# A change to a kernel

A Trainium2 kernel in Tile. Each change is traced through the code before it is run; then its result is given, and at the end why.

## The inputs

From the reference program:

~~~python
kernel_name = 'mk_seq_postln_d2_jaxref_r8_99eb1a'
~~~

The reference program's inputs, by name, type and shape:

~~~text
L0_attn_x: float32 [2, 1024, 128]
L0_attn_Wq: float32 [512, 128]
L0_attn_Wk: float32 [512, 128]
L0_attn_Wv: float32 [1024, 128]
L0_attn_Wg: float32 [1024, 128]
L0_attn_Wo: float32 [128, 1024]
L0_attn_gn_weight: float32 [1024]
L0_attn_gn_bias: float32 [1024]
L0_ffn_norm1_w: float32 [128]
L0_ffn_norm2_w: float32 [128]
L0_ffn_Wq: float32 [128, 128]
L0_ffn_Wdkv: float32 [64, 128]
L0_ffn_Wuk: float32 [128, 64]
L0_ffn_Wuv: float32 [128, 64]
L0_ffn_Wo: float32 [128, 128]
L0_ffn_ln_g: float32 [64]
L0_ffn_ln_b: float32 [64]
L0_ffn_gate_w: float32 [4, 128]
L0_ffn_gate_b: float32 [4]
L0_ffn_W1: float32 [4, 512, 128]
L0_ffn_b1: float32 [4, 512]
L0_ffn_W2: float32 [4, 128, 512]
L0_ffn_b2: float32 [4, 128]
L1_attn_Wq: float32 [128, 128]
L1_attn_bq: float32 [128]
L1_attn_Wk: float32 [128, 128]
L1_attn_bk: float32 [128]
L1_attn_Wv: float32 [128, 128]
L1_attn_bv: float32 [128]
L1_attn_Wo: float32 [128, 128]
L1_ffn_weight: float32 [128, 128]
~~~

## The kernel

This version passes the check below. Parts that the changes do not touch are left out, as marked.

~~~python
from contextlib import ExitStack
import concourse.bass as bass
import concourse.tile as tile
from concourse import mybir
from concourse.masks import make_causal_mask, make_identity
from concourse._compat import with_exitstack
F32 = mybir.dt.float32
AF = mybir.ActivationFunctionType
ALU = mybir.AluOpType
AX = mybir.AxisListType
PSUM = bass.MemoryType.PSUM
P = 128
B, T = 2, 1024
BT = 512
NB = T // BT
NC = BT // P
RH, RD, RV = 8, 64, 128
NG, GH, HD = 4, 4, 8
HW = 32
ONE, NEG0, NEG1 = 8, 9, 10
NE, FF = 4, 512
NF = FF // P
NEG = -1.0e9
NH = NG * GH
VW = HD + 1
VN = (NH - 1) * VW + HW
AHEAD = 11
def _columns(*parts):
    at, out = 0, {}
    for name, n in parts:
        out[name] = (at, n)
        at += n
    return out, at
R_CONST, R_CONST_N = _columns(
    ("cs", 2 * T), ("decay", RH * P), ("gq", RH // 2 * P), ("gk", RH), ("gc", RH // 2)
)
R_W, R_W_N = _columns(
    ("wq", 512), ("wqs", 512), ("wk", 512), ("wks", 512), ("wg", 1024), ("wv", 1024), ("wo", 1024)
)
COLS, COLS_N = _columns(
    ("gn_w", RH), ("gn_b", RH), ("norm1", 1), ("norm2", 1), ("ln_g", 1), ("ln_b", 1),
    ("b1", NE * NF), ("bq", NG), ("bk", NG),
    ("one", 1), ("q_first", 1), ("q_last", 1), ("k_first", 1), ("k_last", 1),
)
M_W, M_W_N = _columns(
    ("wq", 512), ("wqs", 512), ("wdkv", 64), ("wo", 128), ("gate", NE), ("w1", NE * FF), ("w2", NE * FF)
)
M_K, M_K_N = _columns(("wuk", 512), ("wuks", 512), ("wuv", 128))
L_W, L_W_N = _columns(("wq", 512), ("wk", 512), ("wv", 128), ("wo", 128), ("wt", 128))
ROWS, ROWS_N = _columns(("b2", NE * P), ("gate_b", NE), ("bv", P))
@with_exitstack
def block_kernel(
    ctx: ExitStack,
    tc: tile.TileContext,
    x: bass.AP,
    r_const: bass.AP,
    r_w: bass.AP,
    cols: bass.AP,
    m_const: bass.AP,
    m_w: bass.AP,
    m_k: bass.AP,
    l_w: bass.AP,
    rows: bass.AP,
    out: bass.AP,
):
    nc = tc.nc
# ... lines 67 to 80 stand in the diff
    make_identity(nc, ident)
    causal = const.tile([P, BT], F32, name="causal")
    nc.gpsimd.memset(causal, 0.0)
    make_causal_mask(nc, causal[:, BT - P :], mask_val=-1.0e30)
    nhalf = const.tile([P, 16], F32, name="nhalf")
    nc.gpsimd.memset(nhalf, -0.5)
    ones = const.tile([P, P], F32, name="ones")
    nc.gpsimd.memset(ones, 1.0)
    rank = const.tile([P, NE], F32, name="rank")
    for e in range(NE):
        nc.gpsimd.memset(rank[:, e : e + 1], float(NE - e))
    def dims(j):
        return slice(j * HW, j * HW + HD)
    def dense_rows(j):
        return slice(j * HD * NG, (j + 1) * HD * NG)
    cols_sb = const.tile([P, COLS_N], F32, name="cols_sb")
    nc.scalar.dma_start(out=cols_sb, in_=cols)
    def col(name, i=0, rows_=P):
        at, _ = COLS[name]
        return cols_sb[:rows_, at + i : at + i + 1]
    def rstd(var, n, eps, mult=1.0):
        r = small.tile([P, n], F32, tag=f"rstd{n}", name="rstd")
        nc.gpsimd.tensor_scalar(r, var, mult, eps, ALU.mult, ALU.add)
        nc.gpsimd.tensor_tensor(r, r, nhalf[:, :n], ALU.pow)
        return r
    def moments(parts):
        n = len(parts)
        st = small.tile([P, n, 6], F32, tag=f"st{n}", name="st")
        mv = small.tile([P, n, 2], F32, tag=f"mv{n}", name="mv")
        for i, part in enumerate(parts):
# ... lines 111 to 123 stand in the diff
        rpo = rc.enter_context(tc.tile_pool(name="rpo", bufs=2, space=PSUM))
        racc = rc.enter_context(tc.tile_pool(name="racc", bufs=1, space=PSUM))
        rconst = rc.enter_context(tc.tile_pool(name="rconst", bufs=1))
        two = rc.enter_context(tc.tile_pool(name="r2", bufs=2))
        x_sb = {}
        def load_x(m):
            t = two.tile([P, NC, P], F32, tag="x", name=f"x_{m}", bufs=3)
            nc.sync.dma_start(
                out=t, in_=x[m * BT : (m + 1) * BT, :].rearrange("(c p) d -> p c d", p=P)
            )
            x_sb[m] = t
        load_x(0)
        rw = {}
        for i, (name, (at, n)) in enumerate(R_W.items()):
            rw[name] = rconst.tile([P, n], F32, name=f"r_{name}")
            (nc.sync, nc.scalar)[i % 2].dma_start(out=rw[name], in_=r_w[:, at : at + n])
            if i == 1:
                cs = rconst.tile([P, 2, T], F32, name="r_cs")
                at, n = R_CONST["cs"]
                cs_in = r_const[:, at : at + n].rearrange("p (a t) -> p a t", a=2)
                nc.gpsimd.dma_start(out=cs[:, :, :P], in_=cs_in[:, :, :P])
                at = n
                rest = rconst.tile([P, R_CONST_N - n], F32, name="r_rest")
                nc.gpsimd.dma_start(out=rest, in_=r_const[:, at:])
                nc.gpsimd.dma_start(out=cs[:, :, P:], in_=cs_in[:, :, P:])
# ... lines 149 to 155 stand in the diff
        for j in range(GH):
            nc.sync.dma_start(
                out=mcs[dense_rows(j), :],
                in_=m_const[dims(j), :].unsqueeze(1).to_broadcast([HD, NG, 2 * T]),
            )
        mw = load(m_w, {n: M_W[n] for n in M_W if n not in ("w1", "w2")}, P, nc.sync, "m")
        mk = load(m_k, M_K, 64, nc.sync, "mk")
        lw = load(l_w, L_W, P, nc.sync, "l")
        bias = {}
        for name in ("bq", "bk"):
            at, _ = COLS[name]
            bias[name] = const.tile([P, 1], F32, name=f"dense_{name}")
            for j in range(GH):
                nc.sync.dma_start(out=bias[name][dense_rows(j), :], in_=cols[dims(j), at : at + NG])
        rowb = const.tile([P, ROWS_N], F32, name="rowb")
        nc.gpsimd.dma_start(out=rowb, in_=rows.partition_broadcast(P))
        def row(name):
            at, n = ROWS[name]
            return rowb[:, at : at + n]
        def dense_weights():
            for got, names, prefix in (
                (mw, ("wq", "wqs"), "m"), (mk, ("wuk", "wuks"), "m"), (lw, ("wq", "wk"), "l")
            ):
                for name in names:
                    full = got[name].rearrange("p (g j w) -> p j w g", j=GH, w=HW)
                    dense = const.tile([full.shape[0], P], F32, name=f"{prefix}_dense_{name}")
                    nc.gpsimd.tensor_copy(
                        dense.rearrange("p (j d g) -> p j d g", j=GH, d=HD), full[:, :, :HD, :]
                    )
                    got[name] = dense
        def const_of(name):
            at, n = R_CONST[name]
            at -= R_CONST["cs"][1]
            return rest[:, at : at + n]
# ... lines 190 to 193 left out
        wo = rw["wo"].rearrange("p (h f) -> p h f", h=RH)
        wv = rconst.tile([P, RH, RV], F32, name="r_wvc")
# ... lines 196 to 204 left out
        RG = RH // 2
# ... lines 206 to 211 left out
        xT, qT, kT, qd, sg, v, res, mv, pout, state, on = ({} for _ in range(11))
        def transpose_x(n):
# ... lines 214 to 216 left out
            tp = rbank("xT_ps")
# ... lines 218 to 220 left out
        def rotary(n, w, ws, dst, tag):
            pr = rwide("pr")
# ... lines 223 to 225 left out
            at = n % per_seq * P
            tt = two.tile([P, 2, RG, P], F32, tag="rope", name="rope")
# ... lines 228 to 230 left out
            dst[n] = two.tile([P, RG, P], F32, tag=tag, name=tag)
# ... lines 232 to 235 left out
        def gate(n):
            pg = rwide("pg")
# ... lines 238 to 241 left out
        def values(n):
            pv = rwide("pv")
# ... lines 244 to 252 left out
        def scores(n):
            psc = rwide("psc")
            for g in range(RG):
                for a in range(2):
                    rws = slice(a * RD, (a + 1) * RD)
# ... lines 258 to 264 left out
            if not opens(n):
                for g in range(RG):
                    for a in range(2):
                        rws = slice(a * RD, (a + 1) * RD)
# ... lines 269 to 308 left out
        def group_norm(n):
            sq = two.tile([P, 2, RG, P], F32, tag="sq", name="sq")
# ... lines 311 to 337 left out
        def output(n, og):
            py = rbank("py")
# ... lines 340 to 343 left out
            if c == 0:
                res[m] = two.tile([P, NC, P], F32, tag="res", name="res")
                mv[m] = small.tile([P, NC, 2], F32, tag="mv4", name="mv4")
# ... lines 347 to 358 left out
        with tc.manual_schedule():
# ... lines 360 to 364 left out
            gate(0)
# ... lines 366 to 368 left out
            for n in range(n_chunks + 1):
# ... lines 370 to 383 left out
                if nxt:
                    rotary(n + 1, "wq", "wqs", qT, "qT")
                if before:
                    affine(n - 1, pt, og, range(4, RH))
                    nc.vector.tensor_tensor(og, og, sg[n - 1], ALU.mult)
                if n + 2 < n_chunks:
                    transpose_x(n + 2)
                if nxt:
                    rotary(n + 1, "wk", "wks", kT, "kT")
                    decayed_q(n + 1)
                    gate(n + 1)
                if now:
                    normal(n, r)
                if block:
                    layer_norm(*block)
                    block = None
                if before:
                    block = output(n - 1, og)
                if nxt:
                    values(n + 1)
# ... lines 404 to 662 stand in the diff
            pg[:, : NC * NE].rearrange("p (c e) -> p c e", e=NE),
            row("gate_b").unsqueeze(1).to_broadcast([P, NC, NE]),
            ALU.add,
# ... lines 666 to 799 stand in the diff
    inv = (f4(1.0) / np.power(f4(10000.0), np.arange(half, dtype=f4) / f4(half))).astype(f4)
    ang = np.arange(n_pos, dtype=f4)[:, None] * inv[None, :]
    return np.cos(ang, dtype=f4), np.sin(ang, dtype=f4)
def _constants():
    import numpy as np
    f4 = np.float32
    c, s = _rotary(T, RD // 2)
    cs = np.zeros((2, RD // 32, 2, 32, T), f4)
    cs[0] = c.T
    cs[1, :, 0] = -s.T
# ... lines 810 to 814 left out
    scale = RD**-0.5
    decay = np.where(rel >= 0, gamma[:, None, None] ** np.maximum(rel, 0), 0.0) * scale
    decay = decay.reshape(RH // 2, 2, P, P).transpose(2, 1, 0, 3)
    gq = gamma[:, None] ** (n + 1.0) * scale
# ... lines 819 to 823 left out
    c, s = _rotary(T, HD // 2)
    m = np.zeros((2, GH, HW, T), f4)
    m[0, :, : HD // 2] = m[0, :, HD // 2 : HD] = c.T
    m[1, :, : HD // 2] = -s.T
    m[1, :, HD // 2 : HD] = s.T
    m_const = m.reshape(2, P, T).transpose(1, 0, 2).reshape(P, 2 * T)
    marks = np.zeros((GH, HW, 5), f4)
    marks[:, ONE, 0] = 1.0
    marks[:, NEG0, 1] = 1.0
    marks[:, NEG1, 2] = 1.0
    marks[:, NEG1, 3] = NEG * HD**0.5
    marks[:, NEG0, 4] = NEG * HD**0.5
    return r_const, m_const, marks.reshape(P, 5)
def _laid_out(i):
# ... lines 838 to 847 left out
        for name, (at, w) in pack.items():
# ... lines 849 to 860 left out
    m_w = joined(M_W, M_W_N, {
# ... lines 862 to 889 left out
def kernel(**inputs):
# ... lines 891 to 896 left out
    for name, a in laid.items():
        arrays[f"in_{name}"] = np.ascontiguousarray(a)
        args.append(nc.dram_tensor(f"in_{name}", a.shape, F32, kind="ExternalInput").ap())
    args.append(nc.dram_tensor("out_0", (B * T, P), F32, kind="ExternalOutput").ap())
# ... lines 901 to 904 left out
~~~

## The check

Each version is built for the chip and then run in the instruction-level simulator with its race detector on. The run must end, and the outputs must be finite and agree with the reference within bounds. A version can fail by a data race, a semaphore race, a deadlock, NaN or inf, wrong values, a read of memory that it has not written, or a refusal by the build. The simulator fills memory that was never written with NaN and refuses most reads of bytes that still belong to an earlier tile. Tile gives a tile its slot at its first write; tiles of one tag take their slots in the order in which the code first writes them, while other ready work may be reordered; a deadlock over slots is found when the kernel is built. The race detector takes semaphore waits and drains, with what follows from them, as order. Queue order serves between TensorE's matmuls and transposes, except in the row-tile case below; on another engine it does not order a compute instruction's write after an earlier compute instruction's read, whatever the distance. It also counts as data races, when nothing orders them, two engines on one PSUM bank and 32-partition quadrant, reads included; two matmuls from different row tiles of one tiling mode into one bank and quadrant; and two Pool instructions in which different Q7 cores both read or both write the same 16 partitions, the cores being counted from each operand's start partition. A wait on an engine's compute instruction covers its earlier compute instructions. Most reads of SBUF or PSUM bytes last written under another tensor's name are refused, padding included.

## Change 1, to the kernel above

~~~diff
--- before.py
+++ after.py
@@ -67,14 +67,6 @@
     const = ctx.enter_context(tc.tile_pool(name="const", bufs=1))
     keep = ctx.enter_context(tc.tile_pool(name="keep", bufs=1))
     small = ctx.enter_context(tc.tile_pool(name="small", bufs=4))
-    pools = {}
-    def open_banks(stack):
-        pools["ps"] = stack.enter_context(tc.tile_pool(name="ps", bufs=3, space=PSUM))
-        pools["po"] = stack.enter_context(tc.tile_pool(name="po", bufs=2, space=PSUM))
-    def wide(name):
-        return pools["ps"].tile([P, 2, BT], F32, tag="wide", name=name)
-    def bank(name):
-        return pools["po"].tile([P, BT], F32, tag="bank", name=name)
     def mm(o, lhsT, rhs, start=True, stop=True):
         nc.tensor.matmul(o, lhsT, rhs, start=start, stop=stop)
     ident = const.tile([P, P], F32, name="ident")
@@ -111,13 +103,6 @@
             nc.vector.bn_stats(st[:, i, :], part)
             nc.vector.bn_aggr(mv[:, i, :], st[:, i, :])
         return mv
-    def normalize(outs, parts, eps):
-        mv = moments(parts)
-        r = rstd(mv[:, :, 1], len(parts), eps)
-        for i, (o, part) in enumerate(zip(outs, parts)):
-            nc.vector.tensor_scalar(
-                o, part, mv[:, i, 0:1], r[:, i : i + 1], ALU.subtract, ALU.mult
-            )
     x1 = [[keep.tile([P, NC, P], F32, name=f"x1_{b}_{k}") for k in range(NB)] for b in range(B)]
     with ExitStack() as rc:
         rps = rc.enter_context(tc.tile_pool(name="rps", bufs=2, space=PSUM))
@@ -149,7 +134,8 @@
         def load(src, pack, n_rows, engine, prefix):
             got = {}
             for name, (at, n) in pack.items():
-                got[name] = const.tile([n_rows, n], F32, name=f"{prefix}_{name}")
+                pool = rconst if n == NH * HW else const
+                got[name] = pool.tile([n_rows, n], F32, name=f"{prefix}_{name}")
                 engine.dma_start(out=got[name], in_=src[:, at : at + n])
             return got
         mcs = const.tile([P, 2 * T], F32, name="mcs")
@@ -404,259 +390,149 @@
                 if n == 1:
                     dense_weights()
             layer_norm(*block)
+    x2 = x1
     late = ctx.enter_context(tc.tile_pool(name="late", bufs=1))
     for i, name in enumerate(("w1", "w2")):
         at, n = M_W[name]
         mw[name] = late.tile([P, n], F32, name=f"m_{name}")
-        (nc.sync, nc.scalar)[i].dma_start(out=mw[name], in_=m_w[:, at : at + n])
+    def load_experts():
+        for name in ("w1", "w2"):
+            at, n = M_W[name]
+            nc.sync.dma_start(out=mw[name], in_=m_w[:, at : at + n])
     v_aug = [late.tile([P, T // P, VN], F32, name=f"v_aug_{b}") for b in range(B)]
     def v_heads(b):
         return v_aug[b][:, :, : NH * VW].rearrange("p t (h w) -> p t h w", w=VW)
-    for b in range(B):
-        nc.gpsimd.memset(v_aug[b], 0.0)
-        nc.gpsimd.memset(v_heads(b)[:, :, :, HD : HD + 1], 1.0)
-    zeros = late.tile([P, T], F32, name="zeros")
-    nc.gpsimd.memset(zeros, 0.0)
-    m_pad = [late.tile([P, NC, GH, HW], F32, name=f"m_pad_{i}") for i in range(2)]
-    for t in m_pad:
-        nc.gpsimd.memset(t, 0.0)
+    qT = [late.tile([P, NG, T], F32, name=f"qT_{b}") for b in range(B)]
+    kT = [late.tile([P, NG, T], F32, name=f"kT_{b}") for b in range(B)]
+    m_pad = late.tile([P, NC, GH, HW], F32, name="m_pad")
     o_tok = [[late.tile([P, NC, P], F32, name=f"o_tok_{b}_{k}") for k in range(NB)] for b in range(B)]
-    x2 = [[late.tile([P, NC, P], F32, name=f"x2_{b}_{k}") for k in range(NB)] for b in range(B)]
+    w3 = late.tile([P, P], F32, name="w3")
+    sc3 = late.tile([P, 3], F32, name="sc3")
+    ring = ctx.enter_context(tc.tile_pool(name="ring", bufs=1, space=PSUM))
+    work = ctx.enter_context(tc.tile_pool(name="work", bufs=2))
+    jobs_sb = ctx.enter_context(tc.tile_pool(name="jobs", bufs=1))
+    turn = [0]
+    def slot(name):
+        turn[0] += 1
+        return ring.tile([P, BT], F32, tag=f"b{turn[0] % 8}", name=name)
+    def hrows(j):
+        return slice(j * HW, (j + 1) * HW)
+    def block_of(k):
+        return slice(k * BT, (k + 1) * BT)
+    def flat(t):
+        return t.rearrange("p c d -> p (c d)")
     def transposed(src, name):
-        tp = bank(name)
+        tp = slot(name)
         for c in range(NC):
             nc.tensor.transpose(tp[:, c * P : (c + 1) * P], src[:, c, :], ident)
         return tp
-    def rmsnorm_T(work, src, weight):
-        sq = work.tile([P, NC, P], F32, tag="tmp", name="sq")
+    def by_tile(src, w, name):
+        py = slot(name)
+        n = w.shape[1]
+        for c in range(NC):
+            mm(py[:, c * n : (c + 1) * n], src[:, c * P : (c + 1) * P], w)
+        return py
+    def stats(parts):
+        mv = moments(parts)
+        return mv, rstd(mv[:, :, 1], len(parts), 1e-5)
+    def apply(outs, parts, mv, r):
+        for i, (o, part) in enumerate(zip(outs, parts)):
+            nc.vector.tensor_scalar(
+                o, part, mv[:, i, 0:1], r[:, i : i + 1], ALU.subtract, ALU.mult
+            )
+    def tiles(t):
+        return [t[:, c, :] for c in range(NC)]
+    def scratch(tag, name, shape=(P, NC, P)):
+        return jobs_sb.tile(list(shape), F32, tag=tag, name=name)
+    def rmsnorm_T(src, weight, got, lane=""):
+        sq = scratch(lane + "sq", "sq")
         nc.gpsimd.tensor_tensor(sq, src, src, ALU.mult)
+        yield 1
         ss = small.tile([P, NC], F32, tag="ss", name="ss")
         nc.vector.tensor_reduce(ss, sq, AX.X, ALU.add)
         r = rstd(ss, NC, 1e-6, 1.0 / P)
-        xn = work.tile([P, NC, P], F32, tag="xn", name="xn")
+        xn = scratch(lane + "xn", "xn")
         nc.gpsimd.tensor_tensor(xn, src, r.unsqueeze(2).to_broadcast([P, NC, P]), ALU.mult)
+        yield 2
         tp = transposed(xn, "xn_ps")
-        xnT = work.tile([P, BT], F32, tag="xnT", name="xnT")
-        nc.vector.tensor_scalar(xnT, tp, weight, None, ALU.mult)
-        return xnT
-    def attention(qT, kT, masked, scale):
-        stack = ExitStack()
-        ring = stack.enter_context(tc.tile_pool(name="ring", bufs=1, space=PSUM))
-        work = stack.enter_context(tc.tile_pool(name="awork", bufs=2))
-        esp = stack.enter_context(tc.tile_pool(name="es", bufs=3))
-        turn = [0]
-        def slot(name):
-            turn[0] += 1
-            return ring.tile([P, BT], F32, tag=f"b{turn[0] % 8}", name=name)
-        def hrows(j):
-            return slice(j * HW, (j + 1) * HW)
-        steps = [(b, k, g) for b in range(B) for k in range(NB) for g in range(NG)]
-        s_items, t_items = [], []
-        for i, (b, k, g) in enumerate(steps):
-            if masked:
-                s_items += [(i, c, half, BT) for half in range(k) for c in range(NC)]
-                s_items += [(i, c, k, (c + 1) * P) for c in reversed(range(NC))]
-                t_items += [(i, kt, max(0, kt * P - k * BT)) for kt in range((k + 1) * NC)]
-            else:
-                s_items += [(i, c, half, BT) for half in range(NB) for c in range(NC)]
-                t_items += [(i, kt, 0) for kt in range(T // P)]
-        s_last = {it[0]: n for n, it in enumerate(s_items)}
-        t_last = {it[0]: n for n, it in enumerate(t_items)}
-        parts, es, sums = {}, {}, {}
-        def score(item, heads):
-            i, c, half, n = item
-            b, k, g = steps[i]
-            q, kk = qT[b][:, g, :], kT[b][:, g, :]
-            tok = slice(k * BT + c * P, k * BT + (c + 1) * P)
-            if i not in parts:
-                parts[i] = small.tile([P, NC, GH, NB], F32, tag="parts", name="parts")
-            got = []
-            for j in heads:
-                sc = slot("sc")
-                rws = hrows(j)
-                mm(sc[:, :n], q[rws, tok], kk[rws, half * BT : half * BT + n])
-                got.append((j, sc))
-            return got
-        def maxima(item, got):
-            i, c, half, n = item
-            k = steps[i][1]
-            for j, sc in got:
-                part = parts[i][:, c, j, half : half + 1]
-                if masked and half == k:
-                    spare = work.tile([P, BT], F32, tag="spare", name="spare")
-                    nc.vector.tensor_tensor_reduce(
-                        out=spare[:, :n], in0=sc[:, :n], in1=causal[:, BT - n :], scale=1.0,
-                        scalar=-3.0e38, op0=ALU.add, op1=ALU.max, accum_out=part,
-                    )
+        got["xnT"] = scratch(lane + "xnT", "xnT", (P, BT))
+        nc.scalar.activation(got["xnT"], tp, AF.Identity, scale=weight)
+        yield 1
+    def padding(b):
+        nc.gpsimd.memset(v_aug[b], 0.0)
+        nc.gpsimd.memset(v_heads(b)[:, :, :, HD : HD + 1], 1.0)
+        for g in range(NG):
+            nc.gpsimd.memset(qT[b][:, g, :], 0.0)
+            nc.scalar.activation(
+                kT[b][:, g, :], mcs[:, :T], AF.Identity, bias=col("one"), scale=0.0
+            )
+            yield 0
+        for at, name in ((0, "q_first"), (T - 1, "q_last")):
+            t = qT[b][:, :, at]
+            nc.gpsimd.tensor_tensor(t, t, col(name).to_broadcast([P, NG]), ALU.add)
+        yield 1
+    def spread(dst, k, dense):
+        for j in range(GH):
+            nc.sync.dma_start(out=dst[dims(j), :, block_of(k)], in_=dense[dense_rows(j), :])
+    def mla_inputs(b, k, alone=False):
+        got = {}
+        yield from rmsnorm_T(x1[b][k], col("norm1"), got)
+        xnT = got["xnT"]
+        def rotary_dense(dst, w, ws, src, tag):
+            tt = scratch("mrope", "mrope", (P, 2, BT))
+            table = mcs.rearrange("p (a t) -> p a t", a=2)[:, :, block_of(k)]
+            for i, name in enumerate((w, ws)):
+                pr = slot("mpr")
+                mm(pr, name, src)
+                if alone:
+                    nc.vector.tensor_tensor(tt[:, i, :], pr, table[:, i, :], ALU.mult)
                 else:
-                    nc.vector.tensor_reduce(part, sc[:, :n], AX.X, ALU.max)
-        def shifts(i):
-            k = steps[i][1]
-            n_half = k + 1 if masked else NB
-            nc.vector.tensor_reduce(
-                m_pad[i % 2][:, :, :, ONE], parts[i][:, :, :, :n_half], AX.X, ALU.max, negate=True
-            )
-        def enter(i):
-            b, k, g = steps[i]
-            tp = slot("m_ps")
-            src = m_pad[i % 2].rearrange("p c j w -> p c (j w)")
-            for c in range(NC):
-                nc.tensor.transpose(tp[:, c * P : (c + 1) * P], src[:, c, :], ident)
-            blk = qT[b][:, g, k * BT : (k + 1) * BT]
-            nc.vector.tensor_tensor(blk, tp, blk, ALU.add)
-        def shifted(n_item, heads):
-            i, kt, lo = t_items[n_item]
-            b, k, g = steps[i]
-            q, kk = qT[b][:, g, :], kT[b][:, g, :]
-            n = BT - lo
-            if n_item not in es:
-                es[n_item] = esp.tile([P, GH, BT], F32, tag="es", name="es")
-            got = []
-            for j in heads:
-                sct = slot("sct")
-                rws = hrows(j)
-                mm(sct[:, :n], kk[rws, kt * P : (kt + 1) * P], q[rws, k * BT + lo : (k + 1) * BT])
-                got.append((j, sct))
-            return got
-        def exps(n_item, got):
-            i, kt, lo = t_items[n_item]
-            n = BT - lo
-            for j, sct in got:
-                nc.scalar.activation(es[n_item][:, j, :n], sct[:, :n], AF.Exp, scale=scale)
-        def bar(n_item):
-            i, kt, lo = t_items[n_item]
-            if masked and kt * P >= steps[i][1] * BT:
-                d = es[n_item][:, :, :P]
-                nc.gpsimd.affine_select(
-                    out=d, in_=d, pattern=[[0, GH], [1, P]], compare_op=ALU.is_ge, fill=0.0,
-                    base=0, channel_multiplier=-1,
-                )
-        def product(n_item):
-            i, kt, lo = t_items[n_item]
-            b, k, g = steps[i]
-            acc = slot("acc")
-            for j in range(GH):
-                at = (g * GH + j) * VW
-                mm(acc[hrows(j), lo:], v_aug[b][:, kt, at : at + HW], es[n_item][:, j, : BT - lo])
-            if kt == 0:
-                sums[i] = work.tile([P, BT], F32, tag="oT", name="oT")
-                nc.scalar.copy(sums[i], acc)
-            else:
-                part = work.tile([P, BT], F32, tag="part", name="part")
-                nc.scalar.copy(part[:, lo:], acc[:, lo:])
-                nc.gpsimd.tensor_tensor(sums[i][:, lo:], sums[i][:, lo:], part[:, lo:], ALU.add)
-        def finish(i):
-            b, k, g = steps[i]
-            tp = slot("o_ps")
-            for c in range(NC):
-                nc.tensor.transpose(tp[:, c * P : (c + 1) * P], sums[i][:, c * P : (c + 1) * P], ident)
-            tp = tp.rearrange("p (h w) -> p h w", w=HW)
-            rec = small.tile([P, NC * GH], F32, tag="rec", name="rec")
-            nc.vector.reciprocal(rec, tp[:, :, ONE])
-            nc.vector.tensor_tensor(
-                o_tok[b][k][:, :, g * GH * HD : (g + 1) * GH * HD].rearrange(
-                    "p c (j d) -> p c j d", d=HD
-                ),
-                tp[:, :, :HD].rearrange("p (c j) d -> p c j d", c=NC),
-                rec.rearrange("p (c j) -> p c j", c=NC).unsqueeze(3).to_broadcast([P, NC, GH, HD]),
-                ALU.mult,
-            )
-        n_items = len(s_items)
-        with tc.manual_schedule():
-            for tick in range(n_items + AHEAD + 4):
-                si = tick if tick < n_items else None
-                ti = tick - AHEAD if 0 <= tick - AHEAD < n_items else None
-                for s_heads, t_heads in (((0, 1), (2, 3)), ((2, 3), (0, 1))):
-                    got_s = score(s_items[si], s_heads) if si is not None else ()
-                    got_t = shifted(ti, t_heads) if ti is not None else ()
-                    if si is not None:
-                        maxima(s_items[si], got_s)
-                    if ti is not None:
-                        exps(ti, got_t)
-                if ti is not None:
-                    bar(ti)
-                if si is not None and s_last[s_items[si][0]] == si:
-                    shifts(s_items[si][0])
-                ai = tick - AHEAD - 1
-                if 0 <= ai < n_items:
-                    product(ai)
-                si = tick - 1
-                if 0 <= si < n_items and s_last[s_items[si][0]] == si:
-                    enter(s_items[si][0])
-                ai = tick - AHEAD - 3
-                if 0 <= ai < n_items and t_last[t_items[ai][0]] == ai:
-                    finish(t_items[ai][0])
-        stack.close()
-    def project(work, src, w, name):
+                    nc.scalar.copy(tt[:, i, :], pr)
+            if not alone:
+                nc.gpsimd.tensor_tensor(tt, tt, table, ALU.mult)
+            dense = scratch(tag, "dense", (P, BT))
+            engine = nc.vector if alone else nc.gpsimd
+            engine.tensor_tensor(dense, tt[:, 0, :], tt[:, 1, :], ALU.add)
+            spread(dst, k, dense)
+        pl = by_tile(xnT, mw["wdkv"], "pl")
+        plat = scratch("plat", "plat", (P, NC, 64))
+        nc.scalar.copy(flat(plat), pl[:, : NC * 64])
+        yield 1
+        mv, r = stats(tiles(plat))
+        rotary_dense(qT[b], mw["wq"], mw["wqs"], xnT, "sq")
+        yield 2
+        apply(tiles(plat), tiles(plat), mv, r)
+        yield 1
+        tp = slot("lat_ps")
+        for c in range(NC):
+            nc.tensor.transpose(tp[:64, c * P : (c + 1) * P], plat[:, c, :], ident)
+        latT = scratch("joT", "latT", (64, BT))
+        nc.scalar.activation(
+            latT, tp[:64, :], AF.Identity, bias=col("ln_b", 0, 64), scale=col("ln_g", 0, 64)
+        )
+        yield 1
+        pv = by_tile(latT, mk["wuv"], "mpv")
+        nc.scalar.copy(
+            v_heads(b)[:, k * NC : (k + 1) * NC, :, :HD],
+            pv.rearrange("p (c h d) -> p c h d", c=NC, d=HD),
+        )
+        rotary_dense(kT[b], mk["wuk"], mk["wuks"], latT, "xn")
+        yield 1
+    def project(src, w, name, got, tag):
         tp = transposed(src, f"{name}T_ps")
-        oT = work.tile([P, BT], F32, tag="oT", name=f"{name}T")
-        nc.vector.tensor_copy(oT, tp)
-        py = bank(f"{name}_ps")
-        for c in range(NC):
-            mm(py[:, c * P : (c + 1) * P], oT[:, c * P : (c + 1) * P], w)
-        return py
-    def flat(t):
-        return t.rearrange("p c d -> p (c d)")
-    def padding(qT, kT, barred):
-        for g in range(NG):
-            q, k = qT[:, g, :], kT[:, g, :]
-            nc.gpsimd.memset(q, 0.0)
-            nc.scalar.activation(k, zeros, AF.Identity, bias=col("one"))
-            if barred:
-                for t, at, name in (
-                    (q, 0, "q_first"), (q, T - 1, "q_last"), (k, 0, "k_first"), (k, T - 1, "k_last"),
-                ):
-                    nc.gpsimd.tensor_tensor(t[:, at : at + 1], t[:, at : at + 1], col(name), ALU.add)
-    def spread(dst, blk, dense):
-        for j in range(GH):
-            nc.sync.dma_start(out=dst[dims(j), :, blk], in_=dense[dense_rows(j), :])
-    def mla_inputs(work, b, qT, kT):
-        for k in range(NB):
-            blk = slice(k * BT, (k + 1) * BT)
-            xnT = rmsnorm_T(work, x1[b][k], col("norm1"))
-            if k == 0:
-                padding(qT, kT, False)
-            pl = bank("pl")
-            for c in range(NC):
-                mm(pl[:, c * 64 : (c + 1) * 64], xnT[:, c * P : (c + 1) * P], mw["wdkv"])
-            lat = work.tile([P, NC, 64], F32, tag="lat", name="lat")
-            normalize(
-                [lat[:, c, :] for c in range(NC)],
-                [pl[:, c * 64 : (c + 1) * 64] for c in range(NC)],
-                1e-5,
-            )
-            tp = bank("lat_ps")
-            for c in range(NC):
-                nc.tensor.transpose(tp[:64, c * P : (c + 1) * P], lat[:, c, :], ident)
-            latT = work.tile([64, BT], F32, tag="latT", name="latT")
-            nc.vector.tensor_scalar(
-                latT, tp[:64, :], col("ln_g", 0, 64), col("ln_b", 0, 64), ALU.mult, ALU.add
-            )
-            pv = bank("mpv")
-            for c in range(NC):
-                mm(pv[:, c * P : (c + 1) * P], latT[:, c * P : (c + 1) * P], mk["wuv"])
-            nc.scalar.copy(
-                v_heads(b)[:, k * NC : (k + 1) * NC, :, :HD],
-                pv.rearrange("p (c h d) -> p c h d", c=NC, d=HD),
-            )
-            for dst, w, ws, src in (
-                (qT, mw["wq"], mw["wqs"], xnT), (kT, mk["wuk"], mk["wuks"], latT)
-            ):
-                pr = wide("mpr")
-                mm(pr[:, 0, :], w, src)
-                mm(pr[:, 1, :], ws, src)
-                tt = work.tile([P, 2, BT], F32, tag="mrope", name="mrope")
-                nc.vector.tensor_tensor(
-                    tt, pr, mcs.rearrange("p (a t) -> p a t", a=2)[:, :, blk], ALU.mult
-                )
-                dense = work.tile([P, BT], F32, tag="dense", name="dense", bufs=4)
-                nc.vector.tensor_tensor(dense, tt[:, 0, :], tt[:, 1, :], ALU.add)
-                spread(dst, blk, dense)
-    def experts(work, b, k, xa):
-        xnT = rmsnorm_T(work, xa, col("norm2"))
-        pg = bank("pgate")
-        for c in range(NC):
-            mm(pg[:, c * NE : (c + 1) * NE], xnT[:, c * P : (c + 1) * P], mw["gate"])
+        oT = scratch(tag, f"{name}T", (P, BT))
+        nc.scalar.copy(oT, tp)
+        yield 1
+        got["py"] = by_tile(oT, w, f"{name}_ps")
+    def experts(b, k):
+        got = {}
+        yield from project(o_tok[b][k], mw["wo"], "mo", got, "e_xn")
+        xa = scratch("e_xa", "xa")
+        nc.vector.tensor_tensor(flat(xa), got["py"], flat(x1[b][k]), ALU.add)
+        yield 1
+        yield from rmsnorm_T(xa, col("norm2"), got, "e_")
+        xnT = got["xnT"]
+        pg = by_tile(xnT, mw["gate"], "pgate")
         lg = small.tile([P, NC, NE], F32, tag="lg", name="lg")
         nc.vector.tensor_tensor(
             lg,
@@ -666,134 +542,319 @@
         )
         top = small.tile([P, NC], F32, tag="top", name="top")
         oh = small.tile([P, NC, NE], F32, tag="oh", name="oh")
-        top_b = top.unsqueeze(2).to_broadcast([P, NC, NE])
         nc.vector.tensor_reduce(top, lg, AX.X, ALU.max)
-        nc.vector.tensor_tensor(oh, lg, top_b, ALU.is_equal)
+        nc.vector.tensor_tensor(oh, lg, top.unsqueeze(2).to_broadcast([P, NC, NE]), ALU.is_equal)
         nc.vector.tensor_tensor(oh, oh, rank.unsqueeze(1).to_broadcast([P, NC, NE]), ALU.mult)
         top2 = small.tile([P, NC], F32, tag="top2", name="top2")
         nc.vector.tensor_reduce(top2, oh, AX.X, ALU.max)
         nc.vector.tensor_tensor(oh, oh, top2.unsqueeze(2).to_broadcast([P, NC, NE]), ALU.is_equal)
-        acc = work.tile([P, NC, P], F32, tag="res", name="moe_acc")
+        acc = scratch("e_acc", "moe_acc")
         nc.gpsimd.tensor_tensor(acc, x1[b][k], xa, ALU.add)
+        yield 1
+        def first(e, f, hT):
+            ph = slot("ph")
+            at = e * FF + f * P
+            mm(ph, mw["w1"][:, at : at + P], xnT)
+            bias = col("b1", e * NF + f)
+            if f % 2:
+                nc.vector.tensor_scalar(hT[:, f, :], ph, bias, 0.0, ALU.add, ALU.max)
+            else:
+                nc.scalar.activation(hT[:, f, :], ph, AF.Relu, bias=bias)
+        def second(e, c, hT):
+            py = slot("pmoe")
+            for f in range(NF):
+                at = (e * NF + f) * P
+                mm(
+                    py[:, :P], hT[:, f, c * P : (c + 1) * P], mw["w2"][:, at : at + P],
+                    start=f == 0, stop=f == NF - 1,
+                )
+            nc.vector.scalar_tensor_tensor(
+                acc[:, c, :], py[:, :P], oh[:, c, e : e + 1], acc[:, c, :], ALU.mult, ALU.add
+            )
+        def bias_2(e):
+            yb = scratch("e_sq", "yb")
+            nc.gpsimd.tensor_tensor(
+                yb, row("b2")[:, e * P : (e + 1) * P].unsqueeze(1).to_broadcast([P, NC, P]),
+                oh[:, :, e : e + 1].to_broadcast([P, NC, P]), ALU.mult,
+            )
+            nc.gpsimd.tensor_tensor(acc, acc, yb, ALU.add)
         for e in range(NE):
-            hT = work.tile([P, NF, BT], F32, tag="hT", name="hT")
-            for f in range(0, NF, 2):
-                ph = wide("ph")
-                for i in range(2):
-                    at = e * FF + (f + i) * P
-                    mm(ph[:, i, :], mw["w1"][:, at : at + P], xnT)
-                bias = [col("b1", e * NF + f + i) for i in range(2)]
-                nc.scalar.activation(hT[:, f, :], ph[:, 0, :], AF.Relu, bias=bias[0])
-                nc.vector.tensor_scalar(hT[:, f + 1, :], ph[:, 1, :], bias[1], 0.0, ALU.add, ALU.max)
-            py = bank("pmoe")
-            for c in range(NC):
-                for f in range(NF):
-                    at = (e * NF + f) * P
-                    mm(
-                        py[:, c * P : (c + 1) * P], hT[:, f, c * P : (c + 1) * P],
-                        mw["w2"][:, at : at + P], start=f == 0, stop=f == NF - 1,
-                    )
-            ye = work.tile([P, NC, P], F32, tag="tmp", name="ye")
-            nc.vector.tensor_tensor(
-                ye,
-                py.rearrange("p (c d) -> p c d", c=NC),
-                row("b2")[:, e * P : (e + 1) * P].unsqueeze(1).to_broadcast([P, NC, P]),
-                ALU.add,
-            )
-            nc.gpsimd.tensor_tensor(ye, ye, oh[:, :, e : e + 1].to_broadcast([P, NC, P]), ALU.mult)
-            nc.gpsimd.tensor_tensor(acc, acc, ye, ALU.add)
-        normalize(
-            [x2[b][k][:, c, :] for c in range(NC)], [acc[:, c, :] for c in range(NC)], 1e-5
-        )
-    def heads_tiles(pool, name):
-        return [pool.tile([P, NG, T], F32, name=f"{name}_{b}") for b in range(B)]
-    with ExitStack() as mc:
-        qk = mc.enter_context(tc.tile_pool(name="mqk", bufs=1))
-        qT, kT = heads_tiles(qk, "mqT"), heads_tiles(qk, "mkT")
-        with ExitStack() as ic:
-            open_banks(ic)
-            work = ic.enter_context(tc.tile_pool(name="mwork", bufs=2))
-            for b in range(B):
-                mla_inputs(work, b, qT[b], kT[b])
-        attention(qT, kT, True, HD**-0.5)
-    with ExitStack() as ec:
-        open_banks(ec)
-        work = ec.enter_context(tc.tile_pool(name="ework", bufs=2))
-        for b in range(B):
-            for k in range(NB):
-                py = project(work, o_tok[b][k], mw["wo"], "mo")
-                xa = work.tile([P, NC, P], F32, tag="xa", name="xa")
-                nc.vector.tensor_tensor(flat(xa), py, flat(x1[b][k]), ALU.add)
-                experts(work, b, k, xa)
-    w3 = late.tile([P, P], F32, name="w3")
-    below = late.tile([P, P], F32, name="below")
-    sc3 = late.tile([P, 3], F32, name="sc3")
+            hT = scratch("e_hT", "hT", (P, NF, BT))
+            for i in range(0, NF, 2):
+                first(e, i, hT)
+                first(e, i + 1, hT)
+                bias_2(e) if i else None
+                yield 1
+            for i in range(0, NC, 2):
+                second(e, i, hT)
+                second(e, i + 1, hT)
+                yield 1
+        mv, r = stats(tiles(acc))
+        yield 1
+        apply(tiles(x2[b][k]), tiles(acc), mv, r)
+        yield 1
     def ternary():
         wt = lw["wt"]
         rs = small.tile([P, 1], F32, tag="rs", name="rs")
         nc.vector.tensor_reduce(rs, wt, AX.X, ALU.add, apply_absolute_value=True)
-        pw = bank("pw")
+        yield 1
+        pw = slot("pw")
         mm(pw[:, :1], ones, rs)
         nc.vector.tensor_scalar(sc3[:, 0:1], pw[:, :1], 1.0 / (P * P), 1e-5, ALU.mult, ALU.max)
         nc.vector.tensor_scalar(sc3[:, 1:2], sc3[:, 0:1], 0.5, None, ALU.mult)
         nc.vector.tensor_scalar(sc3[:, 2:3], sc3[:, 0:1], -0.5, None, ALU.mult)
         nc.vector.tensor_scalar(w3, wt, sc3[:, 1:2], sc3[:, 0:1], ALU.is_gt, ALU.mult)
+        below = jobs_sb.tile([P, P], F32, tag="xn", name="below")
         nc.vector.tensor_scalar(below, wt, sc3[:, 2:3], sc3[:, 0:1], ALU.is_lt, ALU.mult)
         nc.vector.tensor_tensor(w3, w3, below, ALU.subtract)
-    def attn_inputs(work, b, qT, kT):
+        yield 1
+    def attn_inputs(b, k):
+        at, name = ((0, "k_first"), (T - 1, "k_last"))[k]
+        t = kT[b][:, :, at]
+        nc.gpsimd.tensor_tensor(t, t, col(name).to_broadcast([P, NG]), ALU.add)
+        if k == 0:
+            for g in range(NG):
+                nc.sync.dma_start(
+                    out=qT[b][ONE::HW, g, :],
+                    in_=causal[:GH, :P].unsqueeze(1).to_broadcast([GH, T // P, P]),
+                )
+        tp = transposed(x2[b][k], "x2_ps")
+        x2T = scratch("joT", "x2T", (P, BT))
+        nc.scalar.copy(x2T, tp)
+        yield 1
+        pv = by_tile(x2T, lw["wv"], "lpv")
+        for c in range(NC):
+            nc.vector.tensor_tensor(
+                v_heads(b)[:, k * NC + c, :, :HD],
+                pv[:, c * P : (c + 1) * P].rearrange("p (h d) -> p h d", d=HD),
+                row("bv").rearrange("p (h d) -> p h d", d=HD),
+                ALU.add,
+            )
+        for dst, w, name, tag in (
+            (qT[b], lw["wq"], "bq", "sq"), (kT[b], lw["wk"], "bk", "xn")
+        ):
+            pr = slot("lpr")
+            mm(pr, w, x2T)
+            dense = scratch(tag, "dense", (P, BT))
+            nc.scalar.activation(dense, pr, AF.Identity, bias=bias[name])
+            spread(dst, k, dense)
+        yield 1
+    def outputs(b, k):
+        got = {}
+        yield from project(o_tok[b][k], lw["wo"], "lo", got, "joT")
+        r3 = scratch("sq", "r3")
+        nc.vector.tensor_tensor(flat(r3), got["py"], flat(x2[b][k]), ALU.add)
+        mv, r = stats(tiles(r3))
+        yield 1
+        x3 = scratch("mrope", "x3")
+        apply(tiles(x3), tiles(r3), mv, r)
+        yield 1
+        yield from project(x3, w3, "lf", got, "joT")
+        r4 = scratch("xn", "r4")
+        nc.vector.tensor_tensor(flat(r4), got["py"], flat(x3), ALU.add)
+        mv, r = stats(tiles(r4))
+        yield 1
+        ob = scratch("xnT", "ob")
+        apply(tiles(ob), tiles(r4), mv, r)
+        at = b * T + k * BT
+        nc.sync.dma_start(out=out[at : at + BT, :].rearrange("(c p) d -> p c d", p=P), in_=ob)
+        yield 1
+    scale = HD**-0.5
+    steps = [
+        (a, b, k, g) for a in range(2) for b in range(B) for k in range(NB) for g in range(NG)
+    ]
+    s_items, t_items = [], []
+    for i, (a, b, k, g) in enumerate(steps):
+        if a == 0:
+            s_items += [(i, c, half, BT) for half in range(k) for c in range(NC)]
+            s_items += [(i, c, k, (c + 1) * P) for c in reversed(range(NC))]
+            t_items += [(i, kt, max(0, kt * P - k * BT)) for kt in range((k + 1) * NC)]
+        else:
+            s_items += [(i, c, half, BT) for half in range(NB) for c in range(NC)]
+            t_items += [(i, kt, 0) for kt in range(T // P)]
+    s_last = {it[0]: n for n, it in enumerate(s_items)}
+    t_last = {it[0]: n for n, it in enumerate(t_items)}
+    parts, es, sums = {}, {}, {}
+    def score(item, heads):
+        i, c, half, n = item
+        a, b, k, g = steps[i]
+        tok = slice(k * BT + c * P, k * BT + (c + 1) * P)
+        if i not in parts:
+            parts[i] = small.tile([P, NC, GH, NB], F32, tag="parts", name="parts")
+        got = []
+        for j in heads:
+            sc = slot("sc")
+            rws = hrows(j)
+            mm(sc[:, :n], qT[b][rws, g, tok], kT[b][rws, g, half * BT : half * BT + n])
+            got.append((j, sc))
+        return got
+    def maxima(item, got):
+        i, c, half, n = item
+        a, b, k, g = steps[i]
+        for j, sc in got:
+            part = parts[i][:, c, j, half : half + 1]
+            if a == 0 and half == k:
+                spare = work.tile([P, BT], F32, tag="spare", name="spare", bufs=1)
+                nc.vector.tensor_tensor_reduce(
+                    out=spare[:, :n], in0=sc[:, :n], in1=causal[:, BT - n :], scale=1.0,
+                    scalar=-3.0e38, op0=ALU.add, op1=ALU.max, accum_out=part,
+                )
+            else:
+                nc.vector.tensor_reduce(part, sc[:, :n], AX.X, ALU.max)
+    def shifts(i):
+        a, b, k, g = steps[i]
+        n_half = NB if a else k + 1
+        nc.vector.tensor_reduce(
+            m_pad[:, :, :, ONE], parts[i][:, :, :, :n_half], AX.X, ALU.max, negate=True
+        )
+    def enter(i):
+        a, b, k, g = steps[i]
+        tp = transposed(m_pad.rearrange("p c j w -> p c (j w)"), "m_ps")
+        blk = qT[b][:, g, block_of(k)]
+        nc.vector.tensor_tensor(blk, tp, blk, ALU.add)
+    def shifted(n_item, heads):
+        i, kt, lo = t_items[n_item]
+        a, b, k, g = steps[i]
+        n = BT - lo
+        if n_item not in es:
+            es[n_item] = work.tile([P, GH, BT], F32, tag="es", name="es")
+        got = []
+        for j in heads:
+            sct = slot("sct")
+            rws = hrows(j)
+            mm(
+                sct[:, :n], kT[b][rws, g, kt * P : (kt + 1) * P],
+                qT[b][rws, g, k * BT + lo : (k + 1) * BT],
+            )
+            got.append((j, sct))
+        return got
+    def exps(n_item, got):
+        i, kt, lo = t_items[n_item]
+        n = BT - lo
+        for j, sct in got:
+            nc.scalar.activation(es[n_item][:, j, :n], sct[:, :n], AF.Exp, scale=scale)
+    def bar(n_item):
+        i, kt, lo = t_items[n_item]
+        a, b, k, g = steps[i]
+        if a == 0 and kt * P >= k * BT:
+            d = es[n_item][:, :, :P]
+            nc.gpsimd.affine_select(
+                out=d, in_=d, pattern=[[0, GH], [1, P]], compare_op=ALU.is_ge, fill=0.0,
+                base=0, channel_multiplier=-1,
+            )
+    def product(n_item):
+        i, kt, lo = t_items[n_item]
+        a, b, k, g = steps[i]
+        acc = slot("acc")
+        for j in range(GH):
+            at = (g * GH + j) * VW
+            mm(acc[hrows(j), lo:], v_aug[b][:, kt, at : at + HW], es[n_item][:, j, : BT - lo])
+        if kt == 0:
+            sums[i] = work.tile([P, BT], F32, tag="oT", name="oT")
+            nc.scalar.copy(sums[i], acc)
+        else:
+            part = work.tile([P, BT], F32, tag="part", name="part", bufs=1)
+            nc.scalar.copy(part[:, lo:], acc[:, lo:])
+            nc.gpsimd.tensor_tensor(sums[i][:, lo:], sums[i][:, lo:], part[:, lo:], ALU.add)
+    def finish(i):
+        a, b, k, g = steps[i]
+        tp = transposed(sums[i].rearrange("p (c t) -> p c t", c=NC), "o_ps")
+        tp = tp.rearrange("p (h w) -> p h w", w=HW)
+        rec = small.tile([P, NC * GH], F32, tag="rec", name="rec")
+        nc.vector.reciprocal(rec, tp[:, :, ONE])
+        nc.vector.tensor_tensor(
+            o_tok[b][k][:, :, g * GH * HD : (g + 1) * GH * HD].rearrange(
+                "p c (j d) -> p c j d", d=HD
+            ),
+            tp[:, :, :HD].rearrange("p (c j) d -> p c j d", c=NC),
+            rec.rearrange("p (c j) -> p c j", c=NC).unsqueeze(3).to_broadcast([P, NC, GH, HD]),
+            ALU.mult,
+        )
+    n_items = len(s_items)
+    s_first = {}
+    for n, it in enumerate(s_items):
+        s_first.setdefault(it[0], n)
+    def step_of(a, b, k, g):
+        return ((a * B + b) * NB + k) * NG + g
+    def ends(a, b, k):
+        return t_last[step_of(a, b, k, NG - 1)] + AHEAD + 4
+    def starts(a, b, k):
+        return s_first[step_of(a, b, k, 0)]
+    def setup():
+        load_experts()
+        yield from ternary()
+    class Job:
+        def __init__(self, at, by, stages, after=()):
+            self.at, self.by, self.stages, self.after, self.done = at, by, stages, after, False
+        def step(self, tick):
+            try:
+                self.at = max(self.at, tick) + next(self.stages)
+            except StopIteration:
+                self.done = True
+    light = [
+        Job(0, starts(0, 0, 1), mla_inputs(0, 1)),
+        Job(0, starts(0, 1, 0), padding(1)),
+        Job(0, ends(0, 0, 0), setup()),
+        Job(0, starts(0, 1, 0), mla_inputs(1, 0)),
+        Job(0, starts(0, 1, 1), mla_inputs(1, 1)),
+    ]
+    heavy = []
+    for b in range(B):
+        made = [Job(ends(0, b, k), starts(1, b, 0) - 3, experts(b, k)) for k in range(NB)]
+        heavy += made
         for k in range(NB):
-            blk = slice(k * BT, (k + 1) * BT)
-            tp = transposed(x2[b][k], "x2_ps")
-            x2T = work.tile([P, BT], F32, tag="xnT", name="x2T")
-            nc.vector.tensor_copy(x2T, tp)
-            if k == 0:
-                padding(qT, kT, True)
-            pv = bank("lpv")
-            for c in range(NC):
-                mm(pv[:, c * P : (c + 1) * P], x2T[:, c * P : (c + 1) * P], lw["wv"])
-            for c in range(NC):
-                nc.vector.tensor_tensor(
-                    v_heads(b)[:, k * NC + c, :, :HD],
-                    pv[:, c * P : (c + 1) * P].rearrange("p (h d) -> p h d", d=HD),
-                    row("bv").rearrange("p (h d) -> p h d", d=HD),
-                    ALU.add,
-                )
-            pr = wide("lpr")
-            mm(pr[:, 0, :], lw["wq"], x2T)
-            mm(pr[:, 1, :], lw["wk"], x2T)
-            for i, (dst, name) in enumerate(((qT, "bq"), (kT, "bk"))):
-                dense = work.tile([P, BT], F32, tag="dense", name="dense", bufs=4)
-                nc.scalar.activation(dense, pr[:, i, :], AF.Identity, bias=bias[name])
-                spread(dst, blk, dense)
-    with ExitStack() as ac:
-        qk = ac.enter_context(tc.tile_pool(name="lqk", bufs=1))
-        qT, kT = heads_tiles(qk, "lqT"), heads_tiles(qk, "lkT")
-        with ExitStack() as ic:
-            open_banks(ic)
-            work = ic.enter_context(tc.tile_pool(name="lwork", bufs=2))
-            ternary()
-            for b in range(B):
-                attn_inputs(work, b, qT[b], kT[b])
-        attention(qT, kT, False, HD**-0.5)
-    with ExitStack() as oc:
-        open_banks(oc)
-        work = oc.enter_context(tc.tile_pool(name="owork", bufs=2))
-        for b in range(B):
-            for k in range(NB):
-                py = project(work, o_tok[b][k], lw["wo"], "lo")
-                r3 = work.tile([P, NC, P], F32, tag="r3", name="r3")
-                nc.vector.tensor_tensor(flat(r3), py, flat(x2[b][k]), ALU.add)
-                x3 = work.tile([P, NC, P], F32, tag="x3", name="x3")
-                normalize([x3[:, c, :] for c in range(NC)], [r3[:, c, :] for c in range(NC)], 1e-5)
-                py = project(work, x3, w3, "lf")
-                r4 = work.tile([P, NC, P], F32, tag="r4", name="r4")
-                nc.vector.tensor_tensor(flat(r4), py, flat(x3), ALU.add)
-                ob = work.tile([P, NC, P], F32, tag="ob", name="ob")
-                normalize([ob[:, c, :] for c in range(NC)], [r4[:, c, :] for c in range(NC)], 1e-5)
-                at = b * T + k * BT
-                nc.sync.dma_start(
-                    out=out[at : at + BT, :].rearrange("(c p) d -> p c d", p=P), in_=ob
-                )
+            light.append(
+                Job(ends(0, b, NB - 1), starts(1, b, 0), attn_inputs(b, k), made[k : k + 1])
+            )
+    last_tick = n_items + AHEAD + 4
+    light += [Job(ends(1, b, k), last_tick, outputs(b, k)) for b in range(B) for k in range(NB)]
+    lanes = [heavy, light]
+    def side_work(tick):
+        for lane in lanes:
+            stepped = False
+            while lane:
+                job = lane[0]
+                due = any(j.by <= tick for j in lane)
+                ready = job.at <= tick and not stepped and all(j.done for j in job.after)
+                if not due and not ready:
+                    break
+                job.step(tick)
+                stepped = job.at > tick
+                if job.done:
+                    lane.pop(0)
+    with tc.manual_schedule():
+        first_in, first_pad = mla_inputs(0, 0, True), padding(0)
+        next(first_in)
+        next(first_in)
+        for _ in first_pad:
+            pass
+        for _ in first_in:
+            pass
+        for tick in range(last_tick):
+            si = tick if tick < n_items else None
+            ti = tick - AHEAD if 0 <= tick - AHEAD < n_items else None
+            side_work(tick)
+            for s_heads, t_heads in (((0, 1), (2, 3)), ((2, 3), (0, 1))):
+                got_s = score(s_items[si], s_heads) if si is not None else ()
+                got_t = shifted(ti, t_heads) if ti is not None else ()
+                if si is not None:
+                    maxima(s_items[si], got_s)
+                if ti is not None:
+                    exps(ti, got_t)
+            if ti is not None:
+                bar(ti)
+            if si is not None and s_last[s_items[si][0]] == si:
+                shifts(s_items[si][0])
+            ai = tick - AHEAD - 1
+            if 0 <= ai < n_items:
+                product(ai)
+            si = tick - 1
+            if 0 <= si < n_items and s_last[s_items[si][0]] == si:
+                enter(s_items[si][0])
+            ai = tick - AHEAD - 3
+            if 0 <= ai < n_items and t_last[t_items[ai][0]] == ai:
+                finish(t_items[ai][0])
+        side_work(last_tick)
 def _rotary(n_pos, half):
     import numpy as np
     f4 = np.float32
~~~

### Trace

1. The diff by place, without judgement.
 - Lines 67 to 80: `pools`, `open_banks`, `wide` and `bank` go. PSUM pools `ps` and `po` go with them.
 - Line 111: `normalize` goes. `stats` and `apply` replace it later.
 - Line 149: `load` puts packs of width `NH * HW` = 512 in `rconst`.
 - Line 404 on: `x2 = x1`. `late` now holds w1, w2, `v_aug`, `qT`, `kT`, one `m_pad`, `o_tok`, `w3` and `sc3`. `zeros`, two `m_pad` tiles and their memsets go. New pools are `ring` (PSUM, tags b0 to b7), `work` and `jobs`.
 - Input, expert and output bodies become generators with single-buffer `scratch` tags.
 - Line 666 on: both attentions become one `steps` list with side jobs, all inside one `manual_schedule`.

2. Moved weights. Do the 512-wide tiles die while still needed? The entries are wq and wqs of `M_W`, wuk and wuks of `M_K`, and wq and wk of `L_W`. `dense_weights()` copies all six into `const` tiles and rebinds `got[name] = dense` at `if n == 1:`, inside the `rc` block. w1 and w2 are excluded from that load. Later reads therefore see `const` tiles. Closed.

3. PSUM. `ring` has 8 tags of [P, 512] F32, which is 2 KiB each, so 8 banks. The `rps`, `rpo` and `racc` pools belong to `rc`, which closes before `ring` opens. It fits. Accumulation in `second` runs f = 0..3 into one slot with start only at f = 0, with nothing else started in that bank. Closed.

4. SBUF, roughly in KiB per partition. `late`: w1 8, w2 8, `v_aug` 2 × 5.2 (VN = 15·9 + 32 = 167, times 8, times 4 B), qT 32, kT 32, m_pad 2, o_tok 8, w3 0.5, about 101. `keep` is 8, `const` about 20. `work`: spare 2, es 16, oT 4, part 2, so 24. `jobs`: sq, xn, xnT and joT 8, mrope 4, plat 1, the five 2 KiB `e_` tags 10, e_hT 8, so 31. The sum is about 184 plus a few for `small`, against about 208 usable. The margin is well over 5 KiB. Closed.

5. Slots of single-buffer tags. Can a job hold a `scratch` tile while another job rewrites the tag? Within a lane, jobs run one after another, since `side_work` steps only `lane[0]`. The heavy lane uses `e_` tags; in it `project(..., "e_xn")` is followed by `rmsnorm_T` with lane `e_`, whose `e_xn` comes after oT was read. The light lane uses sq, xn, xnT, mrope, plat and joT. In `mla_inputs`, the dense tile with tag "sq" is written after `ss` has read the old sq. In `outputs`, r3, x3, joT and r4 have separate tags where their lives overlap. `got["py"]` is a ring slot consumed directly after `yield from project`, with no yield between. No tile is needed after its successor's first write. Closed.

6. Start of the schedule. `next(first_in)` twice runs the square and then `xn`. `first_pad` then writes qT[0], kT[0] and v_aug[0] whole, then adds q_first and q_last. The rest of `first_in` spreads the dims of block 0. At tick 0, `score` reads qT[0] and kT[0] rows, all written by the memset, the activation with `scale=0.0` on loaded `mcs`, or the DMA. Block 1 is due by `starts(0, 0, 1)`. Closed.

7. Barred marks. q_first is now added before the masked attention. With q_last it sets rows NEG0 and NEG1 of q, while k there is 0 until `attn_inputs` adds k_first and k_last. The product is finite times 0. Before the second attention the DMA `out=qT[b][ONE::HW, g, :]` clears the old shift from `causal[:GH, :P]`, which is 0 because the mask starts at column BT - P = 384. Four partitions 8, 40, 72, 104 match GH = 4, and 8 × 128 = 1024 columns. Closed.

8. `m_pad`. The old code wrote it whole: `for t in m_pad:` with `nc.gpsimd.memset(t, 0.0)`. Both lines are removed. Who writes the new tile? Every mention in the new text:
 - `m_pad = late.tile([P, NC, GH, HW], F32, name="m_pad")`, which writes nothing.
 - `shifts`: `m_pad[:, :, :, ONE], parts[i][:, :, :, :n_half], AX.X, ALU.max, negate=True`, which writes column 8 of each 32.
 - `enter`: `transposed(m_pad.rearrange("p c j w -> p c (j w)"), "m_ps")`, which reads.
 `padding(b)` memsets `v_aug[b]`, the ONE column of `v_heads` and `qT[b][:, g, :]`, never `m_pad`. No left-out line can do it, because the tile is created inside a fully printed hunk and everything after it up to `_rotary` is printed.

9. First trip. Step 0 is (a, b, k, g) = (0, 0, 0, 0), and its `s_items` are c = 3, 2, 1, 0 at n = 512, 384, 256, 128. So `s_last[0]` = 3. At tick 3 `shifts(0)` writes 4 × 4 = 16 floats per partition. At tick 4 `enter(0)` transposes four [P, 128] slices, reading 512 floats per partition. 496 of them, w = 0..7 and 9..31, have no writer.

10. What those bytes hold. `late` opens after `rc` closed, so its addresses may overlap `rconst`, `r2` and similar tiles, whose last writer has another name; such a read is refused. If they lie on untouched SBUF they are unwritten NaN. Is the read harmless by masking? No: the transpose takes the whole slice, and `nc.vector.tensor_tensor(blk, tp, blk, ALU.add)` adds all 128 rows to the q block. Both cases are a read of memory the kernel did not write for this tile.

11. Earlier candidates. Ticks 0 to 3 touch `score`, `maxima`, and side jobs `mla_inputs(0, 1)`. `spare`, `parts` and ring slots are written before being read. `parts` with `n_half` = 1 reads half 0 only, which all four c wrote. Nothing there fails first.

12. Remaining places. `w1` and `w2` are loaded by `load_experts` in `setup()`, due by `ends(0, 0, 0)`, ahead in the list of `mla_inputs(1, 0)`. Experts for (0, 0) become ready at the same tick, and `lanes = [heavy, light]` steps heavy first, but its first stages are project and norm; the w1 read comes several stages later. `x2 = x1`: `apply` writes x2[b][k] at the end of `experts`, after `acc` and `xa` took x1[b][k]. These look sound and come later anyway.

13. Weighing. The only fault found is certain on every schedule and met at tick 4: the transpose in `enter(0)` reads 31 of every 32 columns of `m_pad` without a writer, since the memset left with the old pair. The forecast is a refused or unwritten read; the same bytes turning up as NaN is the less likely label.

Verdict before the run: it reads memory that it has not written, or goes out of bounds (chance of passing: 3 in 100).

### Result

The version produced NaN or inf.

~~~text
NonfiniteError: dt.float32@sct_7315_set:[[512, 128], [1, 512]]_acted has 223 nonfinite elements, 0.34027099609375%
~~~

## Trying a fix

Steps 8 to 10 found it: `enter` adds unwritten `m_pad` columns to q. In `sct_7315`, only 223 of 128 × 512 elements (0.34 percent) are nonfinite after the activation, so the stale bytes are likely finite and negative NEG marks likely overflow Exp. The lost memset must return.

~~~diff
--- before.py
+++ after.py
@@ -406,4 +406,5 @@
     kT = [late.tile([P, NG, T], F32, name=f"kT_{b}") for b in range(B)]
     m_pad = late.tile([P, NC, GH, HW], F32, name="m_pad")
+    nc.gpsimd.memset(m_pad, 0.0)
     o_tok = [[late.tile([P, NC, P], F32, name=f"o_tok_{b}_{k}") for k in range(NB)] for b in range(B)]
     w3 = late.tile([P, P], F32, name="w3")
~~~

One memset covers all 512 floats per partition; `shifts` rewrites only column ONE, so each `enter` adds zeros to every other row. Tile orders the memset before the Vector write and the TensorE reads. No tile is added and the space total stays. The single `m_pad` is read one tick after its write. The remaining risk is a second fault in the later attention or output jobs that the stop hid; their order and ranges look sound. Chance of passing: 85 in 100.

The patched version passed the check.

The pass bears out the missing memset as the fault. It does not show which rows fed the overflow: the head dims could do it as well as the NEG marks, which meet live k rows only once `attn_inputs` has added them. The memset cures the fault, since each padded column now has a writer, and it gives up no part of the change. The code shows no other place to mend. The patched version was not run on a chip.

## Why change 1 failed

The deciding rule comes from the code: `enter` transposes all of `m_pad`, so every column needs a value, not only the one that `shifts` writes. Before the change, `for t in m_pad:` with its memset gave both pads that value.

For w = 0 to 7 the stale values land on the head dims, where k is live. The maxima were taken before `enter`, so the shift no longer bounds the scores.

A chip would be harmed too: the code adds whatever SBUF held to the queries. The size of that error on a chip was not run.

The trace in hindsight. The place was right, but the reported kind was the one ranked lower. Steps 8 and 9 decided it and hold.

Step 10 is false in "such a read is refused": no refusal of this read came, and the run reached an Exp. The message does not show why the check's rule did not stop it. Its alternative, untouched NaN throughout, does not fit the small count either. Step 13 is false in "the same bytes turning up as NaN is the less likely label": a nonfinite value is what was reported.

Step 8 rightly looked past the left-out lines. The patched version adds only the memset, which settles in the simulator the doubts about space, slots, `x2 = x1`, late expert weights and barred marks in steps 4 to 7 and 12. No second fault showed.

To carry over. When a change merges or moves a padded tile and drops its memset, compare the columns still written with all those the next whole-tile transpose reads. Expect leftovers there to surface later, for example as an overflow in an exponential whose shift was computed before they entered.
